# A change to a kernel

A Trainium2 kernel in raw Bass. Each change is traced through the code before it is run; then its result is given, and at the end why.

## The inputs

From the reference program:

~~~python
kernel_name = 'mk_gnn_preln_d4_gnn_r8_3b8757'
~~~

The reference program's inputs, by name, type and shape:

~~~text
x: float32 [12500, 32]
src: int32 [400000]
dst: int32 [400000]
edge_attr_3: float32 [400000, 3]
edge_attr_32: float32 [400000, 32]
edge_attr_5: float32 [400000, 5]
edge_weight1: float32 [400000, 1]
L1_gnn_Wq: float32 [32, 32]
L1_gnn_Wk: float32 [32, 32]
L1_gnn_Wv: float32 [32, 32]
L1_gnn_Wo: float32 [32, 32]
L2_gnn_W: float32 [32, 32]
L3_gnn_W: float32 [6, 8, 8]
~~~

## The kernel

This version passes the check below. Parts that the changes do not touch are left out, as marked.

~~~python
from contextlib import ExitStack
import math
import numpy as np
import concourse.bass as bass
from concourse import mybir
F32 = mybir.dt.float32
I32 = mybir.dt.int32
I16 = mybir.dt.int16
BF16 = mybir.dt.bfloat16
F32R = mybir.dt.float32r
ALU = mybir.AluOpType
ACT = mybir.ActivationFunctionType
AX_X = mybir.AxisListType.X
P = 128
D = 32
G = 4
J = 25
CH = D * J
RING = 5
LAYERS = 4
PT = 14
SH = 9
BIG = 1.0e30
H0 = 14
PE_COLS = ((6,) * RING, (4,) * RING, (6,) * RING, (2,) * RING)
PE_MAX = max(max(c) for c in PE_COLS)
BIT_BUFS = (3, 2, 3, 2)
TILE_BUFS = (3, 4, 3, 2)
LN_EPS = 1.0e-5
Z_EPS = 1.0e-6
START = 1
HALF = CH // 2
M_COL, Z_COL = D, D + D // 2
LAYER3_TERMS = [(0, 0), (0, 1)] + [(c, i) for c in (1, 2, 3) for i in (2, 3, 4)] + [(c, 5) for c in range(4, 9)]
def gnn_kernel(nc, x_in, src_c, src_pe, dst_c, dst_w, pattern_c, sh_c, wq, wk, wv, wo, w2, w3,
               c_ones, c_tri, c_group, c_iota, c_half, c_sel, c_expand, c_coupling, c_target, out):
    KT = x_in.shape[1]
    NCH = src_c.shape[0]
    TURNS = NCH // RING
    PIECES = KT // PT
    N_PAD = KT * P
    GE = NCH * CH
    E = G * GE
    PC = PT * D
    H1 = KT // H0
    KEYS = PE_MAX * (NCH + 2)
    assert NCH % RING == 0 and KT % PT == 0 and all(sum(PE_COLS[l]) % b[l] == 0 for l in range(LAYERS) for b in (TILE_BUFS, BIT_BUFS))
    assert all(len(set(PE_COLS[l])) == 1 and PE_COLS[l][0] % TILE_BUFS[l] == 0 for l in range(LAYERS))
    h_table = nc.dram_tensor("h_table", [N_PAD, D], F32, kind="Internal").ap()
    q_table = nc.dram_tensor("q_table", [N_PAD, D], F32, kind="Internal").ap()
    q_edges = nc.dram_tensor("q_edges", [E + N_PAD, D], F32, kind="Internal").ap()
    key_rows = nc.dram_tensor("key_rows", [NCH + 2, PE_MAX * P], I16, kind="Internal").ap()
    sums = nc.dram_tensor("sums", [E, D], F32, kind="Internal").ap()
    attn = nc.dram_tensor("attn", [E, 2 * D], F32, kind="Internal").ap()
    q_chunks = q_edges[0:E, :].rearrange("(c p j) f -> c p (j f)", p=P, j=J)
    sums_chunks = sums.rearrange("(c p j) f -> c p (j f)", p=P, j=J)
    attn_chunks = attn.rearrange("(c p j) f -> c p (j f)", p=P, j=J)
    with ExitStack() as ctx:
        def sb(name, shape, dt=F32):
            return ctx.enter_context(nc.sbuf_tensor(name, shape, dt))
        def sem(name):
            return ctx.enter_context(nc.semaphore(name))
        def sems(name, n=RING):
            return [sem(f"{name}{r}") for r in range(n)]
        xs = sb("xs", [P, KT, D])
        end_row = sb("end_row", [P, KT], I32)
        begin_row = sb("begin_row", [P, KT], I32)
        part_mask = sb("part_mask", [P, 4, KT])
        part_mean = sb("part_mean", [P, 4, KT])
        counts = sb("counts", [P, KT])
        border = sb("border", [P, 3, 2 * D])
        ln = sb("ln", [P, 4, PT])
        aw = sb("aw", [P, 6, PT])
        idx = sb("idx", [P, RING, J], I32)
        first_idx = sb("first_idx", [G, 1], I32)
        first_q = sb("first_q", [G, D])
        rows = sb("rows", [P, RING, CH])
        edge_in = sb("edge_in", [P, RING, CH])
        dwin = sb("dwin", [P, RING, CH + 1], I32)
        outs = sb("outs", [P, RING, 2 * CH])
        node_rows = outs[:, :, :].rearrange("p r c -> p (r c)")
        h_parts = sb("h_parts", [P, 2, KT * D], F32R)
        keys = sb("keys", [P, RING, PE_MAX * P], I16)
        h0_of = sb("h0_of", [P, KEYS], I16)
        h0_mask = sb("h0_mask", [P, PE_MAX, H0])
        tile_rows = sb("tile_rows", [P, H0 * D])
        target = sb("target", [P, H1, 2], I16)
        one_hots = [sb(f"one_hot{b}", [P, H1, P], F32R) for b in range(max(TILE_BUFS))]
        bit_hots = [sb(f"bit_hot{b}", [P, H1, P], BF16)[:, :, :] for b in range(2)]
        work = sb("work", [P, 14, CH])
        (hT, qT, keep, qh, prod, u, d, Z, ph, O, mz_m, mz, nb, s_sb) = (work[:, k, :] for k in range(14))
        one_hot_lo = work[:, 5:7, :].rearrange("p a c -> p (a c)").bitcast(BF16).rearrange("p (j n) -> p j n", n=P)
        one_hot_hi = work[:, 7:9, :].rearrange("p a c -> p (a c)").bitcast(BF16)[:, 0:J * KT]\
            .rearrange("p (j n) -> p j n", n=KT)
        node_work = work[:, 10:14, :].rearrange("p a c -> p (a c)")[:, 0:6 * PC].rearrange("p (a c) -> p a c", c=PC)
        h_new, nT, nt = node_work[:, 0:2, :], node_work[:, 2:4, :], node_work[:, 4:6, :]
        mx = sb("mx", [P, CH + 1])
        carry = sb("carry", [P, 4])
        sh_parts, shT = u[:, 0:CH // 2].bitcast(BF16), u[:, CH // 2:CH].bitcast(BF16)
        sh_rest = d[:, 0:J * SH].rearrange("p (j c) -> p j c", c=SH)
        rise = qT
        weighted = [qT, qh, prod]
        bit_hots.append(nb[:, 0:H1 * P // 2].bitcast(BF16).rearrange("p (h n) -> p h n", n=P))
        spare = work[:, 13, 6 * PC - 3 * CH:CH]
        dst_t = spare[:, 0:RING * J].bitcast(I32).rearrange("p (r j) -> p r j", j=J)
        dst_parts = spare[:, RING * J:RING * J + 2 * J].bitcast(I32).rearrange("p (a j) -> p a j", j=J)
        dst_pairs = spare[:, RING * J + 2 * J:RING * J + 4 * J].bitcast(I16).rearrange("p (a j b) -> p a j b", j=J, b=2)
        part_bias = hT[:, 0:4 * KT].rearrange("p (a k) -> p a k", k=KT)
        ones, tri = mx[:, 0:P], mx[:, P:2 * P]
        group_ones = sb("group_ones", [P, P])
        iota = sb("iota", [P, P], I16)
        half = sb("half", [P, 3])
        sel = sb("sel", [P, SH, P], BF16)
        staged = [0]
        def stage(parts, *shape):
            n = int(np.prod(shape))
            at, staged[0] = staged[0], staged[0] + n
            flat = node_rows[0:parts, at:at + n]
            return flat if len(shape) == 1 else flat.rearrange("p (a b) -> p a b", b=shape[1])
        sel_f = stage(P, SH * P)
        expand = stage(8, P)
        coupling = stage(P, len(LAYER3_TERMS), D)
        eps = sb("eps", [P, 1])
        w_in = stage(D, 4, D)
        w_t = stage(D, 3, D)
        w_t_wide = stage(D, 2, P)
        w3_in = stage(8, 6, 8)
        w3_wide = stage(8, 6, D)
        w3_full = stage(P, 6, D)
        t_sum = stage(P, SH, D)
        t_tmp = stage(P, D)
        early = work[:, 2:10, :].rearrange("p a c -> p (a c)")[:, 0:6 * KEYS].rearrange("p (a k) -> p a k", a=3)
        src_i, src_f = [early[:, k, :].bitcast(I32) for k in (0, 1)], [early[:, k, :] for k in (2, 1)]
        key_i16 = stage(P, -(-KEYS // 2)).bitcast(I16)[:, 0:KEYS]
        bd_q = sb("bd_q", [P, P])
        bd_vo = sb("bd_vo", [P, P])
        bd_w2 = sb("bd_w2", [P, P])
        bd_t = sb("bd_t", [P, SH, P])
        banks = [ctx.enter_context(nc.psum_tensor(f"bank{b}", [P, 512], F32)) for b in range(6)]
        bcast = banks[0:3]
        tile_banks = banks[3:6] + banks[0:2]
        node_ps = banks[5]
        acc = ctx.enter_context(nc.psum_tensor("acc", [P, 2, 512], F32))
        consts_loaded, weights_loaded, x_loaded = sem("consts_loaded"), sem("weights_loaded"), sem("x_loaded")
        zeros_ready, q_zeroed = sem("zeros_ready"), sem("q_zeroed")
        idx_loaded, dwin_loaded, edge_loaded = sems("idx_loaded"), sems("dwin_loaded"), sems("edge_loaded")
        dst_loaded = sems("dst_loaded")
        rows_gathered = [sems(f"rows_gathered{a}_") for a in range(2)]
        chunk_begun = sem("chunk_begun")
        parts_ready, keys_ready, keys_stored, keys_loaded = sem("parts_ready"), sem("keys_ready"), sem("keys_stored"), sems("keys_loaded")
        one_hot_made, one_hot_cast, tile_ready, tile_used, picked = sem("one_hot_made"), sem("one_hot_cast"), sem("tile_ready"), sem("tile_used"), sem("picked")
        rows_used, edge_used, keep_ready = sems("rows_used"), sems("edge_used"), sems("keep_ready")
        outs_ready, outs_stored = sems("outs_ready"), sems("outs_stored")
        one_hot_ready, counts_ready, counts_added = sem("one_hot_ready"), sem("counts_ready"), sem("counts_added")
        prod_ready, score_ready, score_copied, nb_ready = sem("prod_ready"), sem("score_ready"), sem("score_copied"), sem("nb_ready")
        decay_in, decay_ready, p_in, p_ready = sem("decay_in"), sem("decay_ready"), sem("p_in"), sem("p_ready")
        mx_ready, rise_ready, mz_m_ready = sem("mx_ready"), sem("rise_ready"), sem("mz_m_ready")
        shT_ready = sem("shT_ready")
        bcast_ready, weighted_ready, weighted_used = sems("bcast_ready", 3), sems("weighted_ready", 3), sems("weighted_used", 3)
        msg_copied = sem("msg_copied")
        mask_made = sem("mask_made")
        step = sem("step")
        h_ready, h_stored = sem("h_ready"), sems("h_stored", 2)
        q_ready, q_stored, q_scattered = sem("q_ready"), sem("q_stored"), sem("q_scattered")
        first_loaded, first_gathered, first_stored = sem("first_loaded"), sem("first_gathered"), sem("first_stored")
        node_index_ready, node_gathered = sem("node_index_ready"), sems("node_gathered", PIECES)
        border_loaded = sem("border_loaded")
        prep_lhs, prep_ps = sem("prep_lhs"), sem("prep_ps")
        var_ready, std_ready = sem("var_ready"), sem("std_ready")
        part_in, part_exp = sem("part_in"), sem("part_exp")
        mix_in, mix_ps, mix_out = sem("mix_in"), sem("mix_ps"), sem("mix_out")
        x_ready, x_stored = sem("x_ready"), sem("x_stored")
        block = ctx.enter_context(nc.Block())
        def use(l, t, more=0):
            return t + (l * TURNS + 1 + more)
        def gathers(l, t, r):
            each = 16 * (J - PE_COLS[l][r])
            return t * each + (each + (16 * TURNS * (J - PE_COLS[l - 2][r]) if l >= 2 else 0))
        per_turn = [sum(c) for c in PE_COLS]
        tile_base = [sum(TURNS * per_turn[k] + PE_COLS[k][0] for k in range(l)) for l in range(LAYERS + 1)]
        def first_tile(l, chunk):
            return chunk // RING * per_turn[l] + sum(PE_COLS[l][0:chunk % RING])
        def tiles(l, chunk, which):
            return [first_tile(l, chunk) + q for q in which if q < PE_COLS[l][chunk % RING]]
        def place(l, i):
            chunk = max(c for c in range(3 * RING) if first_tile(l, c) <= i)
            return chunk, i - first_tile(l, chunk)
        one_hot_base = [tile_base[l] + sum(TILE_BUFS[0:l]) for l in range(LAYERS + 1)]
        def tile_no(base, l, t, i):
            return base[l] + i if t is None else t * per_turn[l] + (base[l] + i)
        def keys_use(l, t, chunk):
            n = l * (TURNS + (1 if chunk % RING < 2 else 0)) + chunk // RING + 1
            return n if t is None else t + n
        def chunk_no(l, t, r, more=0):
            return t * RING + (l * NCH + r + 1 + more)
        @block.sync
        def _(sp):
            sp.dma_start(xs[:, :, :], x_in).then_inc(x_loaded, 16)
            sp.dma_start(src_i[0], src_pe).then_inc(consts_loaded, 16)
            for tile, const in ((ones, c_ones), (tri, c_tri), (group_ones, c_group), (iota, c_iota), (half, c_half),
                                (expand, c_expand)):
                sp.dma_start(tile[:, :], const).then_inc(consts_loaded, 16)
            sp.dma_start(sel_f, c_sel).then_inc(consts_loaded, 16)
            sp.dma_start(coupling[:, :, :], c_coupling).then_inc(consts_loaded, 16)
            sp.dma_start(target[:, :, :], c_target).then_inc(consts_loaded, 16)
            for n, w in enumerate((wq, wk, wv, wo)):
                sp.dma_start(w_in[:, n, :], w).then_inc(weights_loaded, 16)
            sp.dma_start(w3_in[:, :, :], w3.rearrange("n i o -> i n o")).then_inc(weights_loaded, 16)
            sp.wait_ge(zeros_ready, 1)
            for g in range(G):
                sp.dma_start(bd_w2[D * g:D * g + D, D * g:D * g + D], w2).then_inc(weights_loaded, 16)
            sp.dma_start(first_idx[:, :], dst_c[0, 0:P:D, 0:1], allow_slow_non_contiguous=True).then_inc(first_loaded, 16)
            def store_h(n):
                q = n % PIECES
                sp.wait_ge(h_ready, n + 1)
                sp.dma_start(h_table[q * PT * P:(q + 1) * PT * P, :].rearrange("(k p) f -> p k f", p=P),
                             h_new[:, n % 2, :].rearrange("p (k f) -> p k f", f=D)).then_inc(h_stored[n % 2], 16)
            for q in range(PIECES):
                store_h(q)
            sp.wait_ge(keys_ready, 1)
            sp.dma_start(key_rows.rearrange("c k -> (c k)").rearrange("(p n) -> p n", p=P), key_i16).then_inc(keys_stored, 16)
            def load_keys(l, t, chunk):
                n = PE_COLS[l][chunk % RING] * P
                c = bass.ds(chunk if t is None else t * RING + chunk, 1)
                sp.dma_start(keys[:, chunk % RING, 0:n], key_rows[c, PE_MAX * P - n:PE_MAX * P].broadcast_to([P, n]))\
                    .then_inc(keys_loaded[chunk % RING], 16)
            for l in range(LAYERS):
                if l == 0:
                    sp.wait_ge(keys_stored, 16)
                else:
                    sp.wait_ge(one_hot_made, one_hot_base[l] + START)
                load_keys(l, None, 0)
                load_keys(l, None, 1)
                with sp.Fori(0, TURNS) as t:
                    for r in range(RING):
                        c = bass.ds(t * RING + r, 1)
                        sp.wait_ge(rows_used[r], use(l, t, START - 1))
                        sp.dma_start(idx[:, r, :], src_c[c].rearrange("o p j -> (o p) j")).then_inc(idx_loaded[r], 16)
                        sp.wait_ge(keep_ready[r], use(l, t, START - 1))
                        for g in range(G):
                            sp.dma_start(dwin[D * g:D * g + D, r, :],
                                         dst_w[c, g, :].broadcast_to([D, CH + 1])).then_inc(dwin_loaded[r], 16)
                        if l == 0:
                            sp.dma_start(edge_in[:, r, :], pattern_c[c].rearrange("o p c -> (o p) c")).then_inc(edge_loaded[r], 16)
                            sp.wait_ge(one_hot_ready, t * RING + START)
                            sp.dma_start(dst_t[:, r, :], dst_c[c].rearrange("o p j -> (o p) j")).then_inc(dst_loaded[r], 16)
                        if l == 1:
                            sp.wait_ge(first_stored, 16)
                            sp.wait_ge(edge_used[r], t + START)
                            sp.dma_start(edge_in[:, r, :], q_chunks[c].rearrange("o p c -> (o p) c")).then_inc(edge_loaded[r], 16)
                        if l == 3:
                            sp.wait_ge(edge_used[r], t + (TURNS + START))
                            sp.dma_start(edge_in[:, r, 0:J * SH], sh_c[c].rearrange("o p c -> (o p) c")).then_inc(edge_loaded[r], 16)
                        sp.wait_ge(one_hot_made, tile_no(one_hot_base, l, t, first_tile(l, max(r - 2, 0)) + START))
                        load_keys(l, t, r + 2)
                if l == 3:
                    sp.wait_ge(edge_used[0], 2 * TURNS + START)
                    sp.dma_start(edge_in[:, 0, 0:J * SH], sh_c[NCH]).then_inc(edge_loaded[0], 16)
                for r in range(RING):
                    sp.wait_ge(outs_stored[r], 16 * (l + 1) * TURNS + START)
                if l == 1:
                    last = attn_chunks[NCH - 1:NCH, D - 1:3 * D:D, (J - 1) * 2 * D:J * 2 * D]
                    sp.dma_start(border[:, :, :], last.broadcast_to([P, 3, 2 * D])).then_inc(border_loaded, 16)
                else:
                    last = sums_chunks[NCH - 1:NCH, D - 1:3 * D:D, (J - 1) * D:J * D]
                    sp.dma_start(border[:, :, 0:D], last.broadcast_to([P, 3, D])).then_inc(border_loaded, 16)
                for q in range(PIECES):
                    if l < LAYERS - 1:
                        store_h((l + 1) * PIECES + q)
                    if l == 0:
                        sp.wait_ge(q_ready, q + 1)
                        sp.dma_start(q_table[q * PT * P:(q + 1) * PT * P, :].rearrange("(k p) f -> p k f", p=P),
                                     node_rows[:, q * PC:(q + 1) * PC].rearrange("p (k f) -> p k f", f=D)).then_inc(q_stored, 16)
                    if l == LAYERS - 1:
                        sp.wait_ge(x_ready, q + 1)
                        sp.dma_start(out[:, q * PT:(q + 1) * PT, :], xs[:, q * PT:(q + 1) * PT, :]).then_inc(x_stored, 16)
            sp.wait_ge(x_stored, 16 * PIECES)
        @block.gpsimd
        def _(pool):
            for l in range(LAYERS):
                if l == 1:
                    pool.wait_ge(q_zeroed, 16 * TURNS)
                    for q in range(PIECES):
                        pool.wait_ge(q_ready, q + 1)
                        for k in range(q * PT, (q + 1) * PT):
                            nc.gpsimd.indirect_dma_start(
                                out=q_edges[:, :], out_offset=bass.IndirectOffsetOnAxis(ap=begin_row[:, k:k + 1], axis=0),
                                in_=node_rows[:, k * D:(k + 1) * D], in_offset=None).then_inc(q_scattered, 16)
                    pool.wait_ge(first_loaded, 16)
                    pool.wait_ge(q_stored, 16 * PIECES)
                    nc.gpsimd.indirect_dma_start(
                        out=first_q[:, :], out_offset=None, in_=q_table[:, :],
                        in_offset=bass.IndirectOffsetOnAxis(ap=first_idx[:, :], axis=0)).then_inc(first_gathered, 16)
                    pool.wait_ge(first_gathered, 16)
                    pool.wait_ge(q_scattered, 16 * KT)
                    pool.dma_start(q_chunks[0, 0:P:D, 0:D], first_q[:, :]).then_inc(first_stored, 16)
                for a in range(2):
                    pool.wait_ge(h_stored[a], 16 * ((PIECES * (l + 1) + 1 - a) // 2))
                with pool.Fori(0, TURNS) as t:
                    for r in range(RING):
                        pool.wait_ge(rows_used[r], use(l, t, START - 1))
                        pool.wait_ge(idx_loaded[r], use(l, t) * 16)
                        pool.sem_inc(chunk_begun, 1)
                        for j in range(J - PE_COLS[l][r]):
                            nc.gpsimd.indirect_dma_start(
                                out=rows[:, r, j * D:(j + 1) * D], out_offset=None, in_=h_table[:, :],
                                in_offset=bass.IndirectOffsetOnAxis(ap=idx[:, r, j:j + 1], axis=0)).then_inc(rows_gathered[l % 2][r], 16)
                if l == 0:
                    pool.wait_ge(node_index_ready, 1)
                for r in range(RING):
                    pool.wait_ge(outs_stored[r], 16 * (l + 1) * TURNS + START)
                table, width = (attn, 2 * D) if l == 1 else (sums, D)
                for k in range(KT):
                    nc.gpsimd.indirect_dma_start(
                        out=node_rows[:, k * width:(k + 1) * width], out_offset=None, in_=table[:, :],
                        in_offset=bass.IndirectOffsetOnAxis(ap=end_row[:, k:k + 1], axis=0)).then_inc(node_gathered[k // PT], 16)
        @block.scalar
        def _(act):
            for s in (*outs_stored, score_copied, msg_copied):
                act.sem_inc(s, START)
            def std(n):
                act.wait_ge(var_ready, n + 1)
                nc.scalar.activation(ln[:, 2, :], ln[:, 1, :], ACT.Sqrt, bias=eps[:, :], scale=1.0 / D).then_inc(std_ready, 1)
            def mix_copy(n, scale):
                act.wait_ge(mix_ps, n + 1)
                nc.scalar.activation(nT[:, 1, :], node_ps[:, 0:PC], ACT.Copy, scale=scale).then_inc(mix_out, 1)
            def store(l, t, r, chunks, width):
                act.wait_ge(outs_ready[r], use(l, t))
                act.dma_start(chunks[bass.ds(t * RING + r, 1)].rearrange("o p c -> (o p) c"),
                              outs[:, r, 0:width]).then_inc(outs_stored[r], 16)
            def cast_one_hot(l, t, i):
                act.wait_ge(one_hot_made, tile_no(one_hot_base, l, t, i + 1 + START))
                nc.scalar.activation(one_hots[i % TILE_BUFS[l]][:, :, :], bit_hots[i % BIT_BUFS[l]], ACT.Copy).then_inc(one_hot_cast, 1)
            def cast_first(l):
                for i in range(PE_COLS[l][0] + TILE_BUFS[l]):
                    cast_one_hot(l, None, i)
            def cast_next(l, t, r, which):
                for i in tiles(l, r + 1, which):
                    cast_one_hot(l, t, i + TILE_BUFS[l])
            for q in range(PIECES):
                std(q)
            act.wait_ge(zeros_ready, 1)
            cast_first(0)
            with act.Fori(0, TURNS) as t:
                act.dma_start(q_edges[bass.ds(t * (RING * P * J), RING * P * J), :].rearrange("(p r a) f -> p r (a f)", p=P, r=RING),
                              qT.unsqueeze(1).broadcast_to([P, RING, CH])).then_inc(q_zeroed, 16)
                for r in range(RING):
                    cast_next(0, t, r, range(PE_MAX))
                    store(0, t, r, sums_chunks, CH)
            for q in range(PIECES):
                std(PIECES + q)
                mix_copy(q, float(D) ** -0.5)
            cast_first(1)
            with act.Fori(0, TURNS) as t:
                for r in range(RING):
                    n = chunk_no(0, t, r)
# ... lines 357 to 367 left out
                    nc.scalar.activation(u, u, ACT.Exp, scale=-1.0).then_inc(decay_ready, 1)
                    nc.scalar.activation(mz_m, mx[:, 1:CH + 1], ACT.Copy, scale=half[:, 0:1]).then_inc(mz_m_ready, 1)
                    cast_next(1, t, r, range(2, PE_MAX))
                    store(1, t, r, attn_chunks, 2 * CH)
# ... lines 372 to 376 left out
            cast_first(2)
            with act.Fori(0, TURNS) as t:
                for r in range(RING):
                    cast_next(2, t, r, range(PE_MAX))
# ... lines 381 to 384 left out
            cast_first(3)
            with act.Fori(0, TURNS) as t:
                for r in range(RING):
                    cast_next(3, t, r, range(PE_MAX))
# ... lines 389 to 392 left out
        def _(pe):
            for s in weighted_used:
                pe.sem_inc(s, START)
            pe.wait_ge(prep_lhs, 1)
            nc.tensor.matmul(acc[:, 0, 0:D], w_t_wide[:, 0, :], w_t[:, 1, :], start=True, stop=True)
            nc.tensor.matmul(acc[:, 0, D:2 * D], w_t_wide[:, 1, :], w_in[:, 3, :], start=True, stop=True)
            nc.tensor.matmul(acc[:, 1, 0:6 * D], expand[:, :], w3_wide[:, :, :], start=True, stop=True).then_inc(prep_ps, 1)
            def tile_at(base, l, c, i):
                return base[l] + i if c is None else c * PE_COLS[l][0] + (base[l] + i)
            def gather_tile(l, c, i):
                b = i % TILE_BUFS[l]
                pe.wait_ge(one_hot_cast, tile_at(one_hot_base, l, c, i + 1))
                if c is not None or i >= TILE_BUFS[l]:
                    pe.wait_ge(tile_used, tile_at(tile_base, l, c, i + 1 - TILE_BUFS[l]))
                for h1 in range(H1):
                    for part in range(2):
                        last = nc.tensor.matmul(tile_banks[b][:, 0:H0 * D], one_hots[b][:, h1, :],
                                                h_parts[:, part, h1 * H0 * D:(h1 + 1) * H0 * D],
                                                start=(h1 == 0 and part == 0), stop=(h1 == H1 - 1 and part == 1))
                last.then_inc(tile_ready, 1)
            def gather_first(l):
                pe.wait_ge(parts_ready, PIECES * (l + 1))
                for i in range(PE_COLS[l][0]):
                    gather_tile(l, None, i)
            def gather_next(l, c, which):
                for q in which:
                    gather_tile(l, c, PE_COLS[l][0] + q)
            pe.wait_ge(prep_lhs, 2)
            gather_first(0)
            with pe.Fori(0, NCH) as c:
                gather_next(0, c, range(2))
                pe.wait_ge(one_hot_ready, c + (1 + START))
                pe.wait_ge(counts_added, c + START)
                for j in range(J):
                    last = nc.tensor.matmul(acc[:, 0, 0:KT], one_hot_lo[:, j, :], one_hot_hi[:, j, :],
                                            start=(j == 0), stop=(j == J - 1))
                last.then_inc(counts_ready, 1)
                gather_next(0, c, range(2, PE_COLS[0][0]))
            pe.wait_ge(counts_added, NCH + START)
            nc.tensor.matmul(acc[:, 0, 0:KT], tri[:, :], counts[:, :], start=True, stop=True)
            nc.tensor.matmul(acc[:, 1, 0:KT], ones, counts[:, :], start=True, stop=True).then_inc(prep_ps, 1)
            def mix(n, weight):
                pe.wait_ge(mix_in, n + 1)
                nc.tensor.matmul(node_ps[:, 0:PC], weight[:, :], nT[:, 0, :], start=True, stop=True).then_inc(mix_ps, 1)
            for q in range(PIECES):
                mix(q, bd_q)
            gather_first(1)
            with pe.Fori(0, NCH) as c:
                gather_next(1, c, range(PE_COLS[1][0]))
                pe.wait_ge(prod_ready, c + 1)
                pe.wait_ge(score_copied, c + START)
                for a in range(2):
                    last = nc.tensor.matmul(acc[:, a, 0:HALF], group_ones[:, :], prod[:, a * HALF:(a + 1) * HALF],
                                            start=True, stop=True)
                last.then_inc(score_ready, 1)
            for q in range(PIECES):
                mix(PIECES + q, bd_vo)
            gather_first(2)
            with pe.Fori(0, NCH) as c:
                gather_next(2, c, range(PE_COLS[2][0]))
            for q in range(PIECES):
                mix(2 * PIECES + q, bd_w2)
            def spread(c, n):
                pe.wait_ge(weighted_ready[n % 3], c * 6 + (n // 3 + START))
                if n == 0:
                    pe.wait_ge(shT_ready, c + 1)
                half_n = slice((n % 2) * HALF, (n % 2 + 1) * HALF)
                nc.tensor.matmul(bcast[n % 3][:, 0:HALF], sel[:, n // 2, :], shT[:, half_n],
                                 start=True, stop=True).then_inc(bcast_ready[n % 3], 1)
            def couple(c, n):
                pe.wait_ge(weighted_ready[n % 3], c * 6 + (n // 3 + 1 + START))
                if n == 0:
                    pe.wait_ge(msg_copied, c + START)
                nc.tensor.matmul(acc[:, n % 2, 0:HALF], bd_t[:, n // 2, :], weighted[n % 3][:, 0:HALF],
                                 start=(n // 2 == 0), stop=(n // 2 == SH - 1)).then_inc(weighted_used[n % 3], 1)
            gather_first(3)
            with pe.Fori(0, NCH) as c:
                gather_next(3, c, range(1))
                for n in range(3):
                    spread(c, n)
                gather_next(3, c, range(1, TILE_BUFS[3]))
                for n in range(2 * SH):
                    couple(c, n)
                    if n == SH - 2:
                        gather_next(3, c, range(TILE_BUFS[3], PE_COLS[3][0]))
                    if n + 3 < 2 * SH:
                        spread(c, n + 3)
        @block.vector
        def _(v):
            for s in (*rows_used, *keep_ready, *edge_used, *weighted_ready, one_hot_ready, one_hot_made, counts_added):
                v.sem_inc(s, START)
            steps = [0]
            def link(ins):
                steps[0] += 1
                ins.then_inc(step, 1)
                v.wait_ge(step, steps[0])
            def by_edge(ap):
                return ap.rearrange("p (i j) -> p j i", j=J)
            def pairs(ap):
                return ap.rearrange("p a (n b) -> p a n b", b=2)
            def spread_over(ap, n):
                return ap.unsqueeze(2).broadcast_to([P, ap.shape[1], n])
            nc.vector.memset(bd_w2[:, :], 0.0)
            link(nc.vector.memset(qT, 0.0))
# ... lines 497 to 502 left out
            def layer_norm(n, q):
# ... lines 504 to 520 left out
                link(nc.vector.tensor_copy(high, h))
                nc.vector.tensor_tensor(low, h, high, ALU.subtract).then_inc(parts_ready, 1)
                v.wait_ge(parts_ready, n + 1)
            v.wait_ge(x_loaded, 16)
            for q in range(PIECES):
# ... lines 526 to 539 left out
            def make_one_hot(l, t, i):
                chunk, q = place(l, i)
                v.wait_ge(keys_loaded[chunk % RING], keys_use(l, t, chunk) * 16)
                by_pair = [P, H1, P // 2, 2]
                if t is not None or one_hot_base[l] + i >= BIT_BUFS[l]:
                    v.wait_ge(one_hot_cast, tile_no(one_hot_base, l, t, i + 1 - BIT_BUFS[l]))
                nc.vector.tensor_tensor(pairs(bit_hots[i % BIT_BUFS[l]]),
                                        pairs(keys[:, chunk % RING, q * P:(q + 1) * P].unsqueeze(1)).broadcast_to(by_pair),
                                        target[:, :, :].unsqueeze(2).broadcast_to(by_pair), ALU.is_equal).then_inc(one_hot_made, 1)
            def mask_h0(l, t, chunk):
                n = PE_COLS[l][chunk % RING]
                at = chunk * PE_MAX + PE_MAX - n
                of = h0_of[:, bass.ds(at if t is None else t * (RING * PE_MAX) + at, n)]
                nc.vector.tensor_tensor(h0_mask[:, 0:n, :], of.unsqueeze(2).broadcast_to([P, n, H0]),
                                        iota[:, 0:H0].unsqueeze(1).broadcast_to([P, n, H0]), ALU.is_equal).then_inc(mask_made, 1)
            def pick(l, t, i):
                (chunk, q), b = place(l, i), i % TILE_BUFS[l]
                if q == 0:
                    mask_h0(l, t, chunk)
                    v.wait_ge(mask_made, (t * RING if t is not None else 0) + (l * (NCH + 1) + chunk + 1))
                v.wait_ge(tile_ready, tile_no(tile_base, l, t, i + 1))
                if t is not None or tile_base[l] + i > 0:
# ... lines 562 to 566 left out
                v.wait_ge(tile_used, tile_no(tile_base, l, t, i + 1))
                j = J - PE_COLS[l][chunk % RING] + q
                nc.vector.reduce_sum(rows[:, chunk % RING, j * D:(j + 1) * D], tile_rows[:, :].rearrange("p (h f) -> p f h", f=D),
                                     axis=AX_X).then_inc(picked, 1)
            def pick_first(l):
                for i in range(TILE_BUFS[l]):
                    make_one_hot(l, None, i)
                for i in range(PE_COLS[l][0]):
                    pick(l, None, i)
            def pick_next(l, t, r, which):
                for i in tiles(l, r + 1, which):
                    pick(l, t, i)
            def wait_rows(l, t, r):
                v.wait_ge(rows_gathered[l % 2][r], gathers(l, t, r))
                v.wait_ge(picked, tile_no(tile_base, l, t, first_tile(l, r + 1)))
            v.wait_ge(weights_loaded, (5 + G) * 16)
# ... lines 583 to 586 left out
            for k in range(3):
                last = nc.vector.tensor_copy(w3_wide[:, :, 8 + k:D:3], w3_in[:, :, :])
            link(last)
            for n, m in ((0, 0), (1, 2)):
                last = nc.vector.tensor_copy(w_t_wide[:, n, :].rearrange("p (g f) -> p g f", g=G),
                                             w_t[:, m:m + 1, :].broadcast_to([D, G, D]))
            last.then_inc(prep_lhs, 1)
            v.wait_ge(prep_ps, 1)
            for g in range(G):
# ... lines 596 to 600 left out
            for n, (c, i) in enumerate(LAYER3_TERMS):
                to = t_tmp[:, :] if c in seen else t_sum[:, c, :]
                link(nc.vector.tensor_tensor(to, w3_full[:, i, :], coupling[:, n, :], ALU.mult))
                if c in seen:
                    link(nc.vector.tensor_tensor(t_sum[:, c, :], t_sum[:, c, :], t_tmp[:, :], ALU.add))
                seen.add(c)
            for g in range(G):
                q = slice(D * g, D * g + D)
                last = nc.vector.tensor_copy(bd_t[q, :, q], t_sum[q, :, :])
            link(last)
            nc.vector.memset(aw[:, :, :], 0.0).then_inc(prep_lhs, 1)
            def start_chunk(l, t, r):
                v.wait_ge(dwin_loaded[r], use(l, t) * (16 * G))
                nc.vector.tensor_tensor(keep, dwin[:, r, 1:CH + 1], dwin[:, r, 0:CH], ALU.is_equal).then_inc(keep_ready[r], 1)
            pick_first(0)
            steps0 = steps[0]
            per_chunk = 5
            with v.Fori(0, TURNS) as t:
                for r in range(RING):
                    at = [0]
                    def then(ins, r=r, at=at, t=t):
                        at[0] += 1
                        ins.then_inc(step, 1)
                        v.wait_ge(step, t * (RING * per_chunk) + (steps0 + r * per_chunk + at[0]))
# ... lines 625 to 629 left out
                    for to, of, n in ((one_hot_lo, 0, P), (one_hot_hi, 1, KT)):
                        last = nc.vector.tensor_tensor(pairs(to), dst_pairs[:, of, :, :].unsqueeze(2).broadcast_to([P, J, n // 2, 2]),
                                                       pairs(iota[:, 0:n].unsqueeze(1)).broadcast_to([P, J, n // 2, 2]), ALU.is_equal)
                    last.then_inc(one_hot_ready, 1)
                    pick_next(0, t, r, range(2))
                    wait_rows(0, t, r)
# ... lines 636 to 643 left out
                    pick_next(0, t, r, range(4, 5))
                    v.wait_ge(outs_stored[r], t * 16 + (0 * TURNS * 16 + START))
                    nc.vector.transpose(outs[:, r, 0:CH], by_edge(O)).then_inc(outs_ready[r], 1)
                    pick_next(0, t, r, range(5, PE_MAX))
# ... lines 648 to 650 left out
                    assert at[0] == per_chunk
            steps[0] += NCH * per_chunk
            v.wait_ge(prep_ps, 2)
            A = [work[:, k, 0:KT] for k in (2, 3, 4, 5, 6, 7, 8, 9)]
# ... lines 655 to 671 left out
            def row_of(edge):
                link(nc.vector.tensor_scalar(grp, edge, float(GE) - 0.5, None, ALU.is_gt))
                for g in range(2, G):
                    link(nc.vector.tensor_scalar(a, edge, float(g * GE) - 0.5, None, ALU.is_gt))
                    link(nc.vector.tensor_tensor(grp, grp, a, ALU.add))
                link(nc.vector.scalar_tensor_tensor(out=edge, in0=grp, scalar=-float(GE), in1=edge, op0=ALU.mult, op1=ALU.add))
                link(nc.vector.tensor_scalar(a, edge, 1.0 / CH, 0.5 / CH - 0.5, ALU.mult, ALU.add))
                link(nc.vector.tensor_scalar(a, a, 2.0 ** 23 + 2.0 ** 22, None, ALU.add))
                link(nc.vector.tensor_scalar(a, a, -(2.0 ** 23 + 2.0 ** 22), None, ALU.add))
                link(nc.vector.scalar_tensor_tensor(out=edge, in0=a, scalar=float((G - 1) * CH), in1=edge, op0=ALU.mult, op1=ALU.add))
                link(nc.vector.scalar_tensor_tensor(out=edge, in0=grp, scalar=float(CH), in1=edge, op0=ALU.mult, op1=ALU.add))
# ... lines 683 to 695 left out
            def piece(q, width=D, at=0):
                return node_rows[:, q * PT * width:(q + 1) * PT * width].rearrange("p (k f) -> p k f", f=width)[:, :, at:at + D]
            agg = nt[:, 0, :].rearrange("p (k f) -> p k f", f=D)
            part = nt[:, 1, :].rearrange("p (k f) -> p k f", f=D)
            def parts_sum(rows_of_piece, weights):
                link(nc.vector.tensor_tensor(agg, rows_of_piece, spread_over(weights[:, 0, :], D), ALU.mult))
                for g in range(3):
                    link(nc.vector.tensor_tensor(part, spread_over(weights[:, g + 1, :], D),
                                                 border[:, g:g + 1, 0:D].broadcast_to([P, PT, D]), ALU.mult))
                    link(nc.vector.tensor_tensor(agg, agg, part, ALU.add))
            def mixed(n, rows_in, rows_out):
                nc.vector.transpose(nT[:, 0, :], rows_in).then_inc(mix_in, 1)
                v.wait_ge(mix_out, n + 1)
                return nc.vector.transpose(rows_out, nT[:, 1, :])
            def add_h(summand, q):
                high, low = (h_parts[:, k, q * PC:(q + 1) * PC] for k in range(2))
                link(nc.vector.tensor_tensor(nT[:, 0, :], high, low, ALU.add))
                link(nc.vector.tensor_tensor(agg, summand, nT[:, 0, :].rearrange("p (k f) -> p k f", f=D), ALU.add))
            def node_start(l, q):
                if q == 0:
                    v.wait_ge(border_loaded, 16 * (l + 1))
                    v.wait_ge(one_hot_cast, one_hot_base[l + 1])
                v.wait_ge(node_gathered[q], 16 * PT * (l + 1))
                return xs[:, q * PT:(q + 1) * PT, :], slice(q * PT, (q + 1) * PT)
            for q in range(PIECES):
                x, ks = node_start(0, q)
# ... lines 722 to 731 left out
            per_chunk1 = 10
            with v.Fori(0, TURNS) as t:
                for r in range(RING):
                    at = [0]
                    def then(ins, r=r, at=at, t=t):
                        at[0] += 1
                        ins.then_inc(step, 1)
                        v.wait_ge(step, t * (RING * per_chunk1) + (steps1 + r * per_chunk1 + at[0]))
# ... lines 740 to 764 left out
                    then(nc.vector.tensor_copy(mx[:, 0:1], mx[:, CH:CH + 1]))
                    then(nc.vector.scalar_tensor_tensor(out=mz, in0=Z, scalar=half[:, 1:2], in1=mz_m, op0=ALU.mult, op1=ALU.add))
                    v.wait_ge(outs_stored[r], t * 16 + (1 * TURNS * 16 + START))
                    row = outs[:, r, :].rearrange("p (j f) -> p j f", j=J)
                    then(nc.vector.transpose(row[:, :, 0:D], by_edge(O)))
                    nc.vector.transpose(row[:, :, D:2 * D], by_edge(mz)).then_inc(outs_ready[r], 1)
                    assert at[0] == per_chunk1
            steps[0] += NCH * per_chunk1
            link(nc.vector.tensor_scalar(part_bias, part_mask[:, :, :], BIG, -BIG, ALU.mult, ALU.add))
            for q in range(PIECES):
# ... lines 775 to 799 left out
            def plain_chunk(l, t, r, messages, then):
                then(nc.vector.tensor_tensor_scan(O, keep, messages, carry[:, 3:4], ALU.mult, ALU.add))
                then(nc.vector.tensor_copy(carry[:, 3:4], O[:, CH - 1:CH]))
                v.wait_ge(outs_stored[r], t * 16 + (l * TURNS * 16 + START))
                nc.vector.transpose(outs[:, r, 0:CH], by_edge(O)).then_inc(outs_ready[r], 1)
                v.wait_ge(outs_ready[r], use(l, t))
# ... lines 806 to 808 left out
            per_chunk2 = 2
            with v.Fori(0, TURNS) as t:
                for r in range(RING):
                    at = [0]
                    def then(ins, r=r, at=at, t=t):
                        at[0] += 1
                        ins.then_inc(step, 1)
                        v.wait_ge(step, t * (RING * per_chunk2) + (steps2 + r * per_chunk2 + at[0]))
# ... lines 817 to 822 left out
                    assert at[0] == per_chunk2
            steps[0] += NCH * per_chunk2
            for q in range(PIECES):
                x, ks = node_start(2, q)
# ... lines 827 to 833 left out
            def split_sh(t, r, then):
                r1 = (r + 1) % RING
                v.wait_ge(edge_loaded[r1], 16 * (2 * TURNS + 1) if t is None else (t + (2 * TURNS + 1 + (r + 1) // RING)) * 16)
                sh_f = edge_in[:, r1, 0:J * SH].rearrange("p (j c) -> p j c", c=SH)
                then(nc.vector.tensor_copy(sh3[:, :, 0:SH], sh_f))
                nc.vector.tensor_tensor(sh_rest, sh_f, sh3[:, :, 0:SH], ALU.subtract).then_inc(edge_used[r1], 1)
                v.wait_ge(edge_used[r1], TURNS + 1 + START if t is None else t + (TURNS + 1 + (r + 1) // RING + START))
                then(nc.vector.tensor_copy(sh3[:, :, SH:2 * SH], sh_rest))
                then(nc.vector.tensor_tensor(sh3[:, :, 2 * SH:3 * SH], sh_rest, sh3[:, :, SH:2 * SH], ALU.subtract))
                if t is not None:
                    v.wait_ge(bcast_ready[2], t * (6 * RING) + 6 * (r + 1))
                nc.vector.transpose(by_edge(shT), sh_parts).then_inc(shT_ready, 1)
            split_sh(None, -1, link)
            pick_first(3)
            pick_after = [[(2 * SH * (k + 1)) // (n + 1) for k in range(n)] for n in PE_COLS[3]]
            steps3 = steps[0]
            per_chunk3 = 5
            with v.Fori(0, TURNS) as t:
                for r in range(RING):
                    at = [0]
                    def then(ins, r=r, at=at, t=t):
                        at[0] += 1
                        ins.then_inc(step, 1)
                        v.wait_ge(step, t * (RING * per_chunk3) + (steps3 + r * per_chunk3 + at[0]))
# ... lines 858 to 872 left out
                    assert at[0] == per_chunk3
            steps[0] += NCH * per_chunk3
            for q in range(PIECES):
                x, ks = node_start(3, q)
# ... lines 877 to 879 left out
def coupling_coefficients():
    f = math.factorial
    def coefficient(j1, m1, j2, m2, j3, m3):
        if m3 != m1 + m2:
            return 0.0
        pref = (2 * j3 + 1) * f(j3 + j1 - j2) * f(j3 - j1 + j2) * f(j1 + j2 - j3) / f(j1 + j2 + j3 + 1)
        pref *= f(j3 + m3) * f(j3 - m3) * f(j1 - m1) * f(j1 + m1) * f(j2 - m2) * f(j2 + m2)
        s = 0.0
        for k in range(max(0, j2 - j3 - m1, j1 + m2 - j3), min(j1 + j2 - j3, j1 - m1, j2 + m2) + 1):
            s += (-1) ** k / (f(k) * f(j1 + j2 - j3 - k) * f(j1 - m1 - k) * f(j2 + m2 - k)
                              * f(j3 - j2 + m1 + k) * f(j3 - j1 - m2 + k))
        return math.sqrt(pref) * s
    def complex_cg(l1, l2, l3):
        C = np.zeros((2 * l1 + 1, 2 * l2 + 1, 2 * l3 + 1), np.complex128)
        for m1 in range(-l1, l1 + 1):
            for m2 in range(-l2, l2 + 1):
                if -l3 <= m1 + m2 <= l3:
                    C[m1 + l1, m2 + l2, m1 + m2 + l3] = coefficient(l1, m1, l2, m2, l3, m1 + m2)
        return C
    def to_real(l):
        q = np.zeros((2 * l + 1, 2 * l + 1), np.complex128)
        for m in range(-l, 0):
            q[l + m, l + abs(m)] = 1 / np.sqrt(2)
            q[l + m, l - abs(m)] = -1j / np.sqrt(2)
        q[l, l] = 1.0
        for m in range(1, l + 1):
            q[l + m, l + abs(m)] = (-1) ** m / np.sqrt(2)
            q[l + m, l - abs(m)] = 1j * (-1) ** m / np.sqrt(2)
        return (-1j) ** l * q
    found = []
    for l1, l2, l3 in ((0, 0, 0), (0, 1, 1), (1, 0, 1), (1, 1, 0), (1, 1, 1), (2, 1, 1)):
        C = np.einsum("ij,kl,mn,ikn->jlm", to_real(l1), to_real(l2), np.conj(to_real(l3)).T, complex_cg(l1, l2, l3)).real
        found.append(((l1, l2, l3), (C / np.linalg.norm(C)).astype(np.float32)))
    return found
def constants(KT):
    mul = D // 4
# ... lines 916 to 935 left out
    half[:, 2] = p
    return {
        "c_ones": np.ones((P, P), np.float32),
        "c_tri": (p[:, None] <= p[None]).astype(np.float32),
# ... lines 940 to 947 left out
_INS = ("x_in", "src_c", "src_pe", "dst_c", "dst_w", "pattern_c", "sh_c", "wq", "wk", "wv", "wo", "w2", "w3",
        "c_ones", "c_tri", "c_group", "c_iota", "c_half", "c_sel", "c_expand", "c_coupling", "c_target")
def laid_out(a):
    n, e = a["x"].shape[0], a["src"].shape[0]
    KT = -(-n // (P * PT)) * PT
    NCH = e // (G * CH)
    assert NCH * G * CH == e and NCH % RING == 0
    def by_chunk(edges):
        return edges.reshape(G, NCH, D, J, -1).transpose(1, 0, 2, 3, 4).reshape(NCH, P, -1)
    dst = a["dst"]
    before = np.concatenate([np.full(1, -1, dst.dtype), dst[:-1]]).reshape(G, NCH, CH)[:, :, :1]
    windows = np.concatenate([before, dst.reshape(G, NCH, CH)], axis=2).transpose(1, 0, 2)
    sh = np.concatenate([a["edge_weight1"], a["edge_attr_3"], a["edge_attr_5"]], axis=1)
    sh_c = by_chunk(sh)
    src_c = by_chunk(a["src"])
    pe_cols = np.concatenate([src_c, src_c, src_c])[0:NCH + 2, :, J - PE_MAX:J]
    src_pe = np.concatenate([pe_cols.transpose(0, 2, 1).reshape(P, -1), pe_cols.transpose(1, 0, 2).reshape(P, -1)], axis=1)
    x = np.concatenate([a["x"], np.zeros((KT * P - n, D), a["x"].dtype)])
# ... lines 966 to 971 left out
    }
    return {name: np.ascontiguousarray(laid[name]) for name in _INS}
def kernel(**inputs):
    import concourse.bacc as bacc
    from concourse.bass_utils import run_bass_kernel_spmd
    arrays = laid_out({name: np.asarray(a) for name, a in inputs.items()})
    n = inputs["x"].shape[0]
    nc = bacc.Bacc("TRN2", target_bir_lowering=False, num_devices=1)
    args = [nc.dram_tensor(name, a.shape, mybir.dt.from_np(a.dtype), kind="ExternalInput").ap() for name, a in arrays.items()]
    args.append(nc.dram_tensor("out", arrays["x_in"].shape, F32, kind="ExternalOutput").ap())
    gnn_kernel(nc, *args)
    result = run_bass_kernel_spmd(nc, [arrays], core_ids=[0])
    y = result.results[0]["out"]
    return y.transpose(1, 0, 2).reshape(-1, D)[:n]
~~~

## The check

Each version is built for the chip and then run in the instruction-level simulator with its race detector on. The run must end, and the outputs must be finite and agree with the reference within bounds. A version can fail by a data race, a semaphore race, a deadlock, NaN or inf, wrong values, a read of memory that it has not written, or a refusal by the build. The simulator fills memory that was never written with NaN and refuses most reads of bytes that still belong to an earlier tile.

## Change 1, to the kernel above

~~~diff
--- before.py
+++ after.py
@@ -99,6 +99,7 @@
         sh_parts, shT = u[:, 0:CH // 2].bitcast(BF16), u[:, CH // 2:CH].bitcast(BF16)
         sh_rest = d[:, 0:J * SH].rearrange("p (j c) -> p j c", c=SH)
         rise = qT
+        pause = mz_m.rearrange("p (j f) -> p j f", f=D)
         weighted = [qT, qh, prod]
         bit_hots.append(nb[:, 0:H1 * P // 2].bitcast(BF16).rearrange("p (h n) -> p h n", n=P))
         spare = work[:, 13, 6 * PC - 3 * CH:CH]
@@ -146,7 +147,7 @@
         idx_loaded, dwin_loaded, edge_loaded = sems("idx_loaded"), sems("dwin_loaded"), sems("edge_loaded")
         dst_loaded = sems("dst_loaded")
         rows_gathered = [sems(f"rows_gathered{a}_") for a in range(2)]
-        chunk_begun = sem("chunk_begun")
+        chunk_begun, paused = sem("chunk_begun"), sem("paused")
         parts_ready, keys_ready, keys_stored, keys_loaded = sem("parts_ready"), sem("keys_ready"), sem("keys_stored"), sems("keys_loaded")
         one_hot_made, one_hot_cast, tile_ready, tile_used, picked = sem("one_hot_made"), sem("one_hot_cast"), sem("tile_ready"), sem("tile_used"), sem("picked")
         rows_used, edge_used, keep_ready = sems("rows_used"), sems("edge_used"), sems("keep_ready")
@@ -277,6 +278,8 @@
             sp.wait_ge(x_stored, 16 * PIECES)
         @block.gpsimd
         def _(pool):
+            pool.sem_inc(paused, START)
+            paused_chunks = 0
             for l in range(LAYERS):
                 if l == 1:
                     pool.wait_ge(q_zeroed, 16 * TURNS)
@@ -296,15 +299,26 @@
                     pool.dma_start(q_chunks[0, 0:P:D, 0:D], first_q[:, :]).then_inc(first_stored, 16)
                 for a in range(2):
                     pool.wait_ge(h_stored[a], 16 * ((PIECES * (l + 1) + 1 - a) // 2))
+                if l != 1:
+                    pool.wait_ge(parts_ready, PIECES * (l + 1))
                 with pool.Fori(0, TURNS) as t:
                     for r in range(RING):
                         pool.wait_ge(rows_used[r], use(l, t, START - 1))
                         pool.wait_ge(idx_loaded[r], use(l, t) * 16)
+                        if l != 1:
+                            pool.wait_ge(paused, t * RING + (paused_chunks + r + START))
                         pool.sem_inc(chunk_begun, 1)
                         for j in range(J - PE_COLS[l][r]):
                             nc.gpsimd.indirect_dma_start(
                                 out=rows[:, r, j * D:(j + 1) * D], out_offset=None, in_=h_table[:, :],
                                 in_offset=bass.IndirectOffsetOnAxis(ap=idx[:, r, j:j + 1], axis=0)).then_inc(rows_gathered[l % 2][r], 16)
+                            if l != 1:
+                                last = nc.gpsimd.memset(pause[:, j, :], 0.0)
+                        if l != 1:
+                            last.then_inc(paused, 1)
+                if l != 1:
+                    paused_chunks += NCH
+                    pool.wait_ge(paused, paused_chunks + START)
                 if l == 0:
                     pool.wait_ge(node_index_ready, 1)
                 for r in range(RING):
~~~

### Trace

1. The diff, hunk by hunk.
 - Hunk 1: a new view `pause = mz_m.rearrange("p (j f) -> p j f", f=D)`, over `work[:, 10, :]`, 800 fp32 columns, shape [128, 25, 32].
 - Hunk 2: one new semaphore, `paused`.
 - Hunk 3: Pool does `sem_inc(paused, START)` and sets a Python counter `paused_chunks = 0`.
 - Hunk 4: for l = 0, 2, 3, Pool waits `parts_ready >= PIECES * (l + 1)`. Each chunk waits on `paused`, and a Pool memset of `pause[:, j, :]` follows each row gather. The last memset increments `paused`. After the loop the counter grows by NCH and Pool waits for all of them.

2. Which bytes does `pause` cover? The unpack order of `work` is hT 0, qT 1, keep 2, qh 3, prod 4, u 5, d 6, Z 7, ph 8, O 9, mz_m 10, mz 11, nb 12, s_sb 13. Row 10 is also the start of `node_work`, which flattens rows 10 to 13. With PC = 14*32 = 448, `h_new` is flat 0:896, `nT` is 896:1792 and `nt` is 1792:2688. So `pause` (flat 0:800) lies over all of `h_new[:, 0]` and 352 columns of `h_new[:, 1]`. It does not reach `nT` or `nt`. `early` and the eight `A` views stay in rows 2 to 9, `one_hot_lo` and `one_hot_hi` in rows 5 to 8, `bit_hots[2]` in row 12, and `spare` in row 13 from column 2688 - 2400 = 288. None touches row 10.

3. Legality. `mz_m` is an access pattern of 800 columns and 25*32 = 800, so the rearrange fits. The memset writes [128, 32] fp32 in SBUF on GpSimd; the Trainium skill lists memset among that engine's operations, and no PSUM is involved. Index j runs 0 to J - PE_COLS - 1: up to 18 in layers 0 and 2 (6 PE columns), up to 22 in layer 3 (2 columns). All are below 25, and the loop is never empty, so `last` is bound. No SBUF bytes are added.

4. Semaphore supply. Adding the printed declarations gives roughly 120 plus PIECES. The bound `J * KT <= 3200` from `one_hot_hi` keeps KT at 128 or less, hence PIECES at 9 or less. One more is far from the 256 that the Trainium skill (overview) gives per core.

5. Can the memsets hit `h_new` while `store_h` still reads it? Pool first waits `h_stored[a] >= 16 * ((PIECES * (l + 1) + 1 - a) // 2)`. For PIECES = 6, l = 0 that is 48 for a = 0 and 48 for a = 1, three stores each. An odd PIECES of 7 gives 64 and 56 + ... to be recomputed: (7 + 1) // 2 = 4 stores for a = 0 and 7 // 2 = 3 for a = 1, so 64 and 48. Every store so far is counted, so the DMA reads have ended.

6. Can VectorE still read `h_new`? `h_ready` lets the store go before the high/low split ends, so `h_stored` alone would leave `nc.vector.tensor_tensor(low, h, high, ALU.subtract)` open. That instruction increments `parts_ready`, and the preceding `tensor_copy(high, h)` is linked. Each layer_norm adds one; `v.wait_ge(parts_ready, n + 1)` shows n runs across layers. PE also uses `PIECES * (l + 1)` in `gather_first(l)`. The new wait, the same value, closes this reader. The middle of layer_norm is left out, but its final reader is printed.

7. Could the new wait deadlock? Pool in layer l needs VectorE to finish the layer norms of that layer's table. For l = 0 these need x, ScalarE's `std` and stores from SP, none of which waits on Pool's row gathers. For l = 2 and 3 they need `node_gathered` of layer l - 1, issued by Pool before this point. The existing `h_stored` wait already depends on nearly the same work. No cycle.

8. Counts on `paused`. Start value 1. Layer 0, t = 0, r = 0: waits 1, met by START. r = 1: waits 2, needs the last memset of chunk 0. t = 1, r = 0: waits 6, which is 1 + 5 chunks. Last chunk: waits (NCH - 1) + 1 = NCH. After the loop the wait is NCH + 1. Layer 2 starts with `paused_chunks = NCH`, first wait NCH + 1; it ends at 2*NCH + 1. Layer 3 ends at 3*NCH + 1. Layer 1 neither increments nor changes the counter. Every increment comes from Pool, and at each wait the value demanded equals the total issued so far. No other increment can meet it.

9. Does a chunk's last memset speak for its earlier ones? Each Q7 core handles its partitions of every instruction in turn, and the Trainium skill (GPSIMD reference) says an instruction completes only when all eight cores are done. Core k can finish the last memset only after its earlier ones. The warning about consecutive Pool instructions concerns reads of another core's partitions; these memsets read nothing. Rewrites of the same slots by the next chunk come after the `paused` wait.

10. Exit from layer 0: who writes row 10 next? VectorE's layer_norm writes `h_new` after `node_start(0, q)`, which waits `node_gathered[q]`. Those gathers are issued after `pool.wait_ge(paused, paused_chunks + START)`. So the memsets have completed first. The same holds for layer 2, and in layer 3 too the node gathers are issued after the closing `paused` wait.

11. Layer 1 genuinely uses `mz_m`: ScalarE writes it with `nc.scalar.activation(mz_m, mx[:, 1:CH + 1], ...)`, and VectorE reads it into `mz` under `then`. No memset runs in layer 1. Layer 0's memsets precede it through step 10. Before layer 2, `parts_ready >= 3*PIECES` comes after VectorE's layer 1 loop and node phase, so the ScalarE write and the VectorE read are behind it. Zeros there cannot replace a live value.

12. Does any row-10 user remain in layers 0, 2 or 3? Printed code shows O, keep, qT, qh, prod, u, d, nb and the one-hots. `shT` and `sh_parts` are in u, `sh_rest` in d, `weighted` in rows 1, 3 and 4. VectorE's chunk bodies and ScalarE's message copy in layers 2 and 3 are left out, so the message buffer is not visible. That stays open; row 8, row 7 and row 13 are equally available by name.

13. Effect on gathers. The memsets sit between indirect DMAs on Pool but touch neither `rows`, `idx` nor the gather counts, and `gathers(l, t, r)` still counts DMA increments only. They may wait for the port shared with VectorE, which costs time only. `chunk_begun` still rises once per chunk, just after the extra wait; that wait depends only on Pool's own memsets.

14. Weighing. The riskiest new access is the memset over `h_new` at the start of a layer. Its DMA readers are closed by `h_stored` and its VectorE reader by the new `parts_ready` wait; the later rewrite is closed by the final `paused` wait. The residual risk is an unseen use of `mz_m` outside layer 1, which would be a race. Printed lines point to a pass, with correct output and slower pacing.

Verdict before the run: it passes the check (chance of passing: 87 in 100).

### Result

The version passed the check. It also gave the right result on a Trainium2 chip.

## Why change 1 passed

A near version failed with a semaphore race:

~~~text
SemaphoreRace: Pool (I-1150) waits for semaphore $125 rows_gathered0_0 >= 16, which can be met by Pool (I-1125) (incremented it to 16) and also by Pool (I-1143) (incremented it to 112): on hardware the wait may pass after either.
~~~

From that version to this one (the hunks that bear on the fault; 2 others are left out):

~~~diff
--- before.py
+++ after.py
@@ -31,5 +31,4 @@
 START = 1
 HALF = CH // 2
-IN_FLIGHT = 7
 M_COL, Z_COL = D, D + D // 2
 LAYER3_TERMS = [(0, 0), (0, 1)] + [(c, i) for c in (1, 2, 3) for i in (2, 3, 4)] + [(c, 5) for c in range(4, 9)]
@@ -175,7 +175,7 @@
         def use(l, t, more=0):
             return t + (l * TURNS + 1 + more)
-        def gathers(l, t, r, more=0):
+        def gathers(l, t, r):
             each = 16 * (J - PE_COLS[l][r])
-            return t * each + (each + more + (16 * TURNS * (J - PE_COLS[l - 2][r]) if l >= 2 else 0))
+            return t * each + (each + (16 * TURNS * (J - PE_COLS[l - 2][r]) if l >= 2 else 0))
         per_turn = [sum(c) for c in PE_COLS]
         tile_base = [sum(TURNS * per_turn[k] + PE_COLS[k][0] for k in range(l)) for l in range(LAYERS + 1)]
@@ -279,4 +279,6 @@
         @block.gpsimd
         def _(pool):
+            pool.sem_inc(paused, START)
+            paused_chunks = 0
             for l in range(LAYERS):
                 if l == 1:
@@ -298,18 +300,24 @@
                 for a in range(2):
                     pool.wait_ge(h_stored[a], 16 * ((PIECES * (l + 1) + 1 - a) // 2))
+                if l != 1:
+                    pool.wait_ge(parts_ready, PIECES * (l + 1))
                 with pool.Fori(0, TURNS) as t:
                     for r in range(RING):
                         pool.wait_ge(rows_used[r], use(l, t, START - 1))
                         pool.wait_ge(idx_loaded[r], use(l, t) * 16)
+                        if l != 1:
+                            pool.wait_ge(paused, t * RING + (paused_chunks + r + START))
                         pool.sem_inc(chunk_begun, 1)
-                        n = J - PE_COLS[l][r]
-                        for j in range(n):
-                            if j >= IN_FLIGHT:
-                                pool.wait_ge(rows_gathered[l % 2][r], gathers(l, t, r, 16 * (j + 1 - IN_FLIGHT - n)))
-                            elif r > 0:
-                                pool.wait_ge(rows_gathered[l % 2][r - 1], gathers(l, t, r - 1, 16 * (j + 1 - IN_FLIGHT)))
+                        for j in range(J - PE_COLS[l][r]):
                             nc.gpsimd.indirect_dma_start(
                                 out=rows[:, r, j * D:(j + 1) * D], out_offset=None, in_=h_table[:, :],
                                 in_offset=bass.IndirectOffsetOnAxis(ap=idx[:, r, j:j + 1], axis=0)).then_inc(rows_gathered[l % 2][r], 16)
+                            if l != 1:
+                                last = nc.gpsimd.memset(pause[:, j, :], 0.0)
+                        if l != 1:
+                            last.then_inc(paused, 1)
+                if l != 1:
+                    paused_chunks += NCH
+                    pool.wait_ge(paused, paused_chunks + START)
                 if l == 0:
                     pool.wait_ge(node_index_ready, 1)
~~~

The most delicate point is how Pool paces its gathers. The near version waited inside a chunk on `rows_gathered[l % 2][r]` once `j >= IN_FLIGHT`. In layer 0, with r = 0 and j = 7, n is 19, so the wait asks for 304 + 16 * (8 - 7 - 19) = 16. Seven gathers, totalling 112, had by then been issued on that one semaphore. The message names this wait: it can be met by the increment to 16 or by the one to 112.

The rule comes from the message. The DMA page supports it: DMAs in flight that share a semaphore can fill each other's count.

The passing version has no wait at such a partial count. Pool is paced by `pool.wait_ge(paused, t * RING + (paused_chunks + r + START))`. Only one increment per chunk reaches `paused`, from the last memset, and the next chunk's memsets are issued after that wait. `wait_rows` asks for the chunk's full total, and the slot is refilled only after `rows_used[r]`.

The new memsets are a second risk, because `pause` lies over `h_new`. `pool.wait_ge(parts_ready, PIECES * (l + 1))` puts them after VectorE's last printed read, `h_stored` puts them after the stores, and the closing `paused` wait precedes the node gathers that let VectorE write there again.

The trace in hindsight. The forecast was right. Steps 6, 8 and 10 decided it: the `parts_ready` wait, the one-increment-per-wait count on `paused`, and the closing wait. Recounted, the first waits are 1, 2 and 6, the last in the loop is NCH and the one after it NCH + 1.

Step 5 has one false fragment, "gives 64 and 56 + ...". The second value is 16 * (7 // 2) = 48, which the same step then gives.

Step 13 kept the gather counts but did not say that only full totals are awaited, which is what separates this version from the near one.

Step 12 rested on left-out chunk bodies and guessed at free rows. The clean run shows no race there in the simulator, and the chip result was right. Step 6 rested partly on the left-out middle of `layer_norm`.

To carry over. When DMA issue is throttled, check whether a wait asks for a partial count on a semaphore that several DMAs in flight increment. If compute instructions pace the issue instead, check every reader and later writer of the bytes they overwrite.
